# DLRM tower: gram tile double-buffered with one doubled scratch write per block, one-hot id loads streamed from the scalar queue, three-batch one-hot ring, output stored tile by tile

A Trainium2 kernel in raw Bass, reviewed for correctness before it was run.

## The reference

~~~python
import numpy as np
import jax
import jax.numpy as jnp
def _softmax(x, axis=-1):
    return jax.nn.softmax(x, axis=axis)
def _gelu(x):
    return jax.nn.gelu(x, approximate=True)
def _silu(x):
    return jax.nn.silu(x)
def _sigmoid(x):
    return jax.nn.sigmoid(x)
def _layernorm(x, axis=-1, eps=1e-05):
    m = jnp.mean(x, axis=axis, keepdims=True)
    v = jnp.var(x, axis=axis, keepdims=True)
    return (x - m) / jnp.sqrt(v + eps)
def _scatter_add(tgt, idx, src, axis=0):
    return tgt.at[idx].add(src)
def _segment_sum(src, seg, n):
    return jax.ops.segment_sum(src, seg, n)
kernel_name = 'mk_dlrm_tower_d1_rec_r8_3bea3f'
def setup_inputs(seed: int=0):
    np.random.seed(seed)
    _w = jnp.asarray
    def _rec_inputs():
        import jax
        import jax.numpy as jnp
        _tk = jax.random.key(seed)
        ids = jnp.stack([jax.random.randint(jax.random.fold_in(_tk, 200 + f), (2048,), 0, v, jnp.int32) for f, v in enumerate([12500, 125000, 1250, 12500, 12500, 12500, 1250, 12500, 1250, 12500, 1000, 1250, 12500, 1250, 1000, 1250, 12500, 1000, 1000, 1000, 1000, 1250, 1250, 1250, 1000, 1000])], axis=1)
        tbl_0 = 0.05 * jax.random.normal(jax.random.fold_in(_tk, 500 + 0), (12500, 128), jnp.float32)
        tbl_1 = 0.05 * jax.random.normal(jax.random.fold_in(_tk, 500 + 1), (125000, 128), jnp.float32)
        tbl_2 = 0.05 * jax.random.normal(jax.random.fold_in(_tk, 500 + 2), (1250, 128), jnp.float32)
        tbl_3 = 0.05 * jax.random.normal(jax.random.fold_in(_tk, 500 + 3), (12500, 128), jnp.float32)
        tbl_4 = 0.05 * jax.random.normal(jax.random.fold_in(_tk, 500 + 4), (12500, 128), jnp.float32)
        tbl_5 = 0.05 * jax.random.normal(jax.random.fold_in(_tk, 500 + 5), (12500, 128), jnp.float32)
        tbl_6 = 0.05 * jax.random.normal(jax.random.fold_in(_tk, 500 + 6), (1250, 128), jnp.float32)
        tbl_7 = 0.05 * jax.random.normal(jax.random.fold_in(_tk, 500 + 7), (12500, 128), jnp.float32)
        tbl_8 = 0.05 * jax.random.normal(jax.random.fold_in(_tk, 500 + 8), (1250, 128), jnp.float32)
        tbl_9 = 0.05 * jax.random.normal(jax.random.fold_in(_tk, 500 + 9), (12500, 128), jnp.float32)
        tbl_10 = 0.05 * jax.random.normal(jax.random.fold_in(_tk, 500 + 10), (1000, 128), jnp.float32)
        tbl_11 = 0.05 * jax.random.normal(jax.random.fold_in(_tk, 500 + 11), (1250, 128), jnp.float32)
        tbl_12 = 0.05 * jax.random.normal(jax.random.fold_in(_tk, 500 + 12), (12500, 128), jnp.float32)
        tbl_13 = 0.05 * jax.random.normal(jax.random.fold_in(_tk, 500 + 13), (1250, 128), jnp.float32)
        tbl_14 = 0.05 * jax.random.normal(jax.random.fold_in(_tk, 500 + 14), (1000, 128), jnp.float32)
        tbl_15 = 0.05 * jax.random.normal(jax.random.fold_in(_tk, 500 + 15), (1250, 128), jnp.float32)
        tbl_16 = 0.05 * jax.random.normal(jax.random.fold_in(_tk, 500 + 16), (12500, 128), jnp.float32)
        tbl_17 = 0.05 * jax.random.normal(jax.random.fold_in(_tk, 500 + 17), (1000, 128), jnp.float32)
        tbl_18 = 0.05 * jax.random.normal(jax.random.fold_in(_tk, 500 + 18), (1000, 128), jnp.float32)
        tbl_19 = 0.05 * jax.random.normal(jax.random.fold_in(_tk, 500 + 19), (1000, 128), jnp.float32)
        tbl_20 = 0.05 * jax.random.normal(jax.random.fold_in(_tk, 500 + 20), (1000, 128), jnp.float32)
        tbl_21 = 0.05 * jax.random.normal(jax.random.fold_in(_tk, 500 + 21), (1250, 128), jnp.float32)
        tbl_22 = 0.05 * jax.random.normal(jax.random.fold_in(_tk, 500 + 22), (1250, 128), jnp.float32)
        tbl_23 = 0.05 * jax.random.normal(jax.random.fold_in(_tk, 500 + 23), (1250, 128), jnp.float32)
        tbl_24 = 0.05 * jax.random.normal(jax.random.fold_in(_tk, 500 + 24), (1000, 128), jnp.float32)
        tbl_25 = 0.05 * jax.random.normal(jax.random.fold_in(_tk, 500 + 25), (1000, 128), jnp.float32)
        _rk = jax.random.fold_in(_tk, 7)
        r_dense_features = -0.000520686 + 1.00062 * jax.random.normal(jax.random.fold_in(_rk, 101), (2048, 128), jnp.float32)
        W_top1 = 0.0405887 * jax.random.normal(jax.random.fold_in(_tk, 801), (607, 512), jnp.float32)
        W_top2 = 0.0441942 * jax.random.normal(jax.random.fold_in(_tk, 802), (512, 256), jnp.float32)
        W_top3 = 0.0625 * jax.random.normal(jax.random.fold_in(_tk, 803), (256, 1), jnp.float32)
        b_top1 = jnp.zeros((512,), jnp.float32)
        b_top2 = jnp.zeros((256,), jnp.float32)
        return (r_dense_features, ids, tbl_0, tbl_1, tbl_2, tbl_3, tbl_4, tbl_5, tbl_6, tbl_7, tbl_8, tbl_9, tbl_10, tbl_11, tbl_12, tbl_13, tbl_14, tbl_15, tbl_16, tbl_17, tbl_18, tbl_19, tbl_20, tbl_21, tbl_22, tbl_23, tbl_24, tbl_25, W_top1, b_top1, W_top2, b_top2, W_top3)
    r_dense_features, ids, tbl_0, tbl_1, tbl_2, tbl_3, tbl_4, tbl_5, tbl_6, tbl_7, tbl_8, tbl_9, tbl_10, tbl_11, tbl_12, tbl_13, tbl_14, tbl_15, tbl_16, tbl_17, tbl_18, tbl_19, tbl_20, tbl_21, tbl_22, tbl_23, tbl_24, tbl_25, W_top1, b_top1, W_top2, b_top2, W_top3 = _rec_inputs()
    def _L0_rec_setup():
        import jax, jax.numpy as jnp
        import numpy as np
        F = 26
        B, D = (2048, 128)
        _IU0, _IU1 = np.triu_indices(F + 1, k=1)
        _IU0 = jnp.asarray(_IU0)
        _IU1 = jnp.asarray(_IU1)
        key = jax.random.key(seed)
        k1, k2 = jax.random.split(key)
        dense_features = jax.random.normal(k1, (B, D), dtype=jnp.float32)
        sparse_features = jax.random.normal(k2, (B, F, D), dtype=jnp.float32)
        return {'dense_features': dense_features, 'sparse_features': sparse_features}
    _L0_rec_all = _L0_rec_setup()
    _L0_rec_in = {k: v for k, v in _L0_rec_all.items() if k in ()}
    del _L0_rec_all
    return {'r_dense_features': r_dense_features, 'ids': ids, 'tbl_0': tbl_0, 'tbl_1': tbl_1, 'tbl_2': tbl_2, 'tbl_3': tbl_3, 'tbl_4': tbl_4, 'tbl_5': tbl_5, 'tbl_6': tbl_6, 'tbl_7': tbl_7, 'tbl_8': tbl_8, 'tbl_9': tbl_9, 'tbl_10': tbl_10, 'tbl_11': tbl_11, 'tbl_12': tbl_12, 'tbl_13': tbl_13, 'tbl_14': tbl_14, 'tbl_15': tbl_15, 'tbl_16': tbl_16, 'tbl_17': tbl_17, 'tbl_18': tbl_18, 'tbl_19': tbl_19, 'tbl_20': tbl_20, 'tbl_21': tbl_21, 'tbl_22': tbl_22, 'tbl_23': tbl_23, 'tbl_24': tbl_24, 'tbl_25': tbl_25, 'W_top1': W_top1, 'b_top1': b_top1, 'W_top2': W_top2, 'b_top2': b_top2, 'W_top3': W_top3}
def reference(r_dense_features, ids, tbl_0, tbl_1, tbl_2, tbl_3, tbl_4, tbl_5, tbl_6, tbl_7, tbl_8, tbl_9, tbl_10, tbl_11, tbl_12, tbl_13, tbl_14, tbl_15, tbl_16, tbl_17, tbl_18, tbl_19, tbl_20, tbl_21, tbl_22, tbl_23, tbl_24, tbl_25, W_top1, b_top1, W_top2, b_top2, W_top3):
    import jax
    import jax.numpy as jnp
    def _L0_rec_ref(dense_features, sparse_features):
        import jax, jax.numpy as jnp
        import numpy as np
        F = 26
        B, D = (2048, 128)
        _IU0, _IU1 = np.triu_indices(F + 1, k=1)
        _IU0 = jnp.asarray(_IU0)
        _IU1 = jnp.asarray(_IU1)
        combined = jnp.concatenate([dense_features[:, None, :], sparse_features], axis=1)
        interactions = jnp.einsum('bfd,bgd->bfg', combined, combined)
        interactions_flat = interactions[:, _IU0, _IU1]
        return jnp.concatenate([dense_features, interactions_flat], axis=1)
    e = jnp.stack([tbl_0[ids[:, 0]], tbl_1[ids[:, 1]], tbl_2[ids[:, 2]], tbl_3[ids[:, 3]], tbl_4[ids[:, 4]], tbl_5[ids[:, 5]], tbl_6[ids[:, 6]], tbl_7[ids[:, 7]], tbl_8[ids[:, 8]], tbl_9[ids[:, 9]], tbl_10[ids[:, 10]], tbl_11[ids[:, 11]], tbl_12[ids[:, 12]], tbl_13[ids[:, 13]], tbl_14[ids[:, 14]], tbl_15[ids[:, 15]], tbl_16[ids[:, 16]], tbl_17[ids[:, 17]], tbl_18[ids[:, 18]], tbl_19[ids[:, 19]], tbl_20[ids[:, 20]], tbl_21[ids[:, 21]], tbl_22[ids[:, 22]], tbl_23[ids[:, 23]], tbl_24[ids[:, 24]], tbl_25[ids[:, 25]]], axis=1)
    z = _L0_rec_ref(r_dense_features, e)
    z = z.reshape(z.shape[0], -1)
    h = jnp.concatenate([z, r_dense_features], axis=1)
    h = jnp.maximum(h @ W_top1 + b_top1, 0.0)
    h = jnp.maximum(h @ W_top2 + b_top2, 0.0)
    y = h @ W_top3
    return y
_drawn_inputs = setup_inputs
def setup_inputs(seed=0):
    import zlib
    import numpy as np
    out = dict(_drawn_inputs(seed))
    spreads = {'b_top1': (0.0, 0.1), 'b_top2': (0.0, 0.1)}
    factors = {}
    for name, (base, spread) in spreads.items():
        noise = np.random.default_rng([zlib.crc32(name.encode()), seed]).standard_normal(out[name].shape)
        drawn = base * np.exp(spread * noise) if base else spread * noise
        out[name] = jnp.asarray(drawn.astype(out[name].dtype))
    for name, factor in factors.items():
        out[name] = (out[name] * factor).astype(out[name].dtype)
    return out
~~~

## The kernel before

This version passed the check below.

~~~python
import numpy as np
import concourse.bass as bass
import concourse.mybir as mybir
from contextlib import ExitStack
FP32 = mybir.dt.float32
FP32R = mybir.dt.float32r
INT32 = mybir.dt.int32
UINT32 = mybir.dt.uint32
ALU = mybir.AluOpType
ACT = mybir.ActivationFunctionType
BATCH, D = 2048, 128
TABLE_ROWS = [12500, 125000, 1250, 12500, 12500, 12500, 1250, 12500, 1250, 12500, 1000, 1250, 12500,
              1250, 1000, 1250, 12500, 1000, 1000, 1000, 1000, 1250, 1250, 1250, 1000, 1000]
N_TABLES = len(TABLE_ROWS)
HID1, HID2 = 512, 256
ONEHOT_ROWS = 1000
ONEHOT = [f for f in range(N_TABLES) if TABLE_ROWS[f] == ONEHOT_ROWS][:7]
GATHERED = [f for f in range(N_TABLES) if f not in ONEHOT]
NO, NG = len(ONEHOT), len(GATHERED)
F = 1 + N_TABLES
ORDER = [0] + [1 + f for f in GATHERED] + [1 + f for f in ONEHOT]
TILE = 128
TILES = BATCH // TILE
SC = 4
SUPERS = TILES // SC
SCB = SC * TILE
S4 = 4
GRP = TILE // S4
KROWS = 125
KT = ONEHOT_ROWS // KROWS
HALF = F // 2
JEXT = F + HALF
PI = 9
NP3 = F // PI
PAIRS = PI * HALF
TRF = 4
NTR = -(-NG // TRF)
Q_L1, Q_L2, Q_L3 = 3, 5, 7
GPB = 4
NGR = GRP // GPB
RING = 4
BATCH_OH = RING // 2
BATCHES = KT // BATCH_OH
def dlrm_tower(nc, dense_t, idx_rows, ids_onehot, tables, w_dense, w_pairs, b1, w2, b2, w3, out):
    ctx = ExitStack()
    with ctx:
        def sb(name, shape, dt=FP32):
            return ctx.enter_context(nc.sbuf_tensor(name, shape, dt))
        def ps(name, shape):
            return ctx.enter_context(nc.psum_tensor(name, shape, FP32))
        def sem(name):
            return ctx.enter_context(nc.semaphore(name))
        rows = sb("rows", [128, SC, NG, D])
        idx_all = sb("idx_all", [128, TILES * NG], INT32)
        idx = sb("idx", [128, SC, NG], INT32)
        feat = sb("feat", [128, 2, GRP, S4, F])
        picked = sb("picked", [128, NO, SCB])
        tab_hi = sb("tab_hi", [KROWS, NO, KT, D], FP32R)
        tab_lo = sb("tab_lo", [KROWS, NO, KT, D], FP32R)
        ids_bc = sb("ids_bc", [KROWS, NO, SCB], INT32)
        onehot = sb("onehot", [KROWS, RING, SCB], FP32R)
        row_int = sb("row_int", [KROWS, KT], INT32)
        row_no = sb("row_no", [KROWS, KT])
        gram = sb("gram", [S4 * F, S4 * F, GRP])
        pairs = sb("pairs", [PAIRS, 2, NP3, TILE])
        dense = sb("dense", [128, BATCH])
        wd = feat[:, 1].rearrange("p g s f -> p (g s f)")[:, 0:2 * HID1].rearrange("p (h n) -> p h n", h=2)
        wds = sb("wds", [128, HID1])
        wp = sb("wp", [PAIRS, NP3, HID1])
        w2s = sb("w2s", [128, HID1 // 128, HID2])
        w3s = sb("w3s", [128, HID2 // 128])
        b1s = sb("b1s", [128, HID1 // 128])
        b2s = sb("b2s", [128, HID2 // 128])
        h1 = sb("h1", [128, HID1 // 128, TILE])
        h2 = sb("h2", [128, HID2 // 128, TILE])
        y = sb("y", [1, BATCH])
        ident = sb("ident", [128, 128])
        scratch = [nc.dram_tensor(f"gram_scratch{p}", [S4, (F + 1) * JEXT * GRP], FP32, kind="Internal").ap()
                   for p in range(2)]
        ps_tr = ps("ps_tr", [128, 2, 512])
        ps_gr = ps("ps_gr", [128, 2, 512])
        ps_oh = ps("ps_oh", [128, 2, 512])
        ps_l1 = ps("ps_l1", [128, 512])
        ps_l2 = ps("ps_l2", [128, 512])
        idx_in = sem("idx_in")
        tile_begun = sem("tile_begun")
        idx_set = sem("idx_set")
        rows_in = [sem(f"rows_in{t}") for t in range(SC)]
        tab_in = [sem(f"tab_in{n}") for n in range(4)]
        tab_h = sem("tab_h")
        tab_l = sem("tab_l")
        ids_in = sem("ids_in")
        w_in = sem("w_in")
        dense_in = sem("dense_in")
        rowno_i = sem("rowno_i")
        rowno_f = sem("rowno_f")
        ident0 = sem("ident0")
        ident1 = sem("ident1")
        wds_ok = sem("wds_ok")
        oh_set = sem("oh_set")
        oh_used = sem("oh_used")
        pick_sb = sem("pick_sb")
        tr_ps = sem("tr_ps")
        tr_sb = [sem("tr_sb_act"), sem("tr_sb_dve")]
        side = sem("side")
        gr_ps = sem("gr_ps")
        gr_sb = [sem("gr_sb_act"), sem("gr_sb_dve")]
        scr_in = sem("scr_in")
        pairs_in = [sem("pairs_in0"), sem("pairs_in1")]
        l1_ps = sem("l1_ps")
        l1_sb = sem("l1_sb")
        l2_ps = sem("l2_ps")
        l2_sb = sem("l2_sb")
        l3_ps = sem("l3_ps")
        y_sb = sem("y_sb")
        y_out = sem("y_out")
        W_IN = 16 * 6
        SCRW = 16 * 2 * S4
        PRW = 16 * NP3 * S4
        def fills(par, n):
            return (n + 1 - par) // 2
        def tr_copy(t, j):
            n = min(TRF, NG - TRF * j)
            f0 = 1 + TRF * j
            return (feat[:, t % 2, :, :, f0:f0 + n].rearrange("d g s f -> d f s g"),
                    ps_tr[:, (NTR * t + j) % 2, 0:n * TILE].rearrange("d (f s g) -> d f s g", f=n, s=S4))
        def gr_copy(q):
            return (gram[:, :, GPB * q:GPB * q + GPB],
                    ps_gr[0:S4 * F, q % 2, 0:GPB * S4 * F].rearrange("p (g c) -> p c g", g=GPB))
        block = ctx.enter_context(nc.Block())
        @block.sync
        def _(sp):
            def load_ids(k):
                sp.dma_start(ids_bc[:], ids_onehot[:, bass.ds(k * SCB, SCB)].unsqueeze(0)
                             .to_broadcast([KROWS, NO, SCB])).then_inc(ids_in, 16)
            sp.dma_start(idx_all[:], idx_rows).then_inc(idx_in, 16)
            load_ids(0)
            for n in range(NO):
                if n >= 4:
                    sp.wait_ge(tab_l, n - 3)
                sp.dma_start(rows[0:KROWS, 2 + n % 2, 8 * (n // 2 % 2):8 * (n // 2 % 2) + 8, :],
                             tables[ONEHOT[n]].rearrange("(p k) d -> p k d", k=KT)).then_inc(tab_in[n % 4], 16)
            sp.dma_start(dense[:], dense_t).then_inc(dense_in, 16)
            def superchunk(k, first, last):
                for t in range(SC):
                    tile = SC * k + t
                    n_gram = sp.compute_val(NGR // 2 * (tile + 1))
                    n_back = sp.compute_val(PRW * (2 * k + t // 2))
                    n_scratch = sp.compute_val(SCRW * (tile + 1))
                    n_layer1 = None if first and t < 2 else sp.compute_val(tile - 1)
                    if t == SC - 1 and not last:
                        sp.wait_ge(oh_set, BATCHES * NO * (k + 1))
                        load_ids(k + 1)
                    sp.wait_ge(gr_sb[0], n_gram)
                    sp.wait_ge(gr_sb[1], n_gram)
                    if not (first and t < 2):
                        sp.wait_ge(l1_ps, n_layer1)
                        sp.wait_ge(pairs_in[t % 2], n_back)
                    for s in range(S4):
                        block_s = gram[F * s:F * s + F, F * s:F * s + F, :]
                        to = scratch[t % 2][s, 0:F * JEXT * GRP].rearrange("(i j g) -> i j g", i=F, j=JEXT)
                        sp.dma_start(to[:, 0:F, :], block_s).then_inc(scr_in, 16)
                        sp.dma_start(to[F - HALF:F, F:JEXT, :],
                                     gram[F * s + F - HALF:F * s + F, F * s:F * s + HALF, :]).then_inc(scr_in, 16)
                    sp.wait_ge(scr_in, n_scratch)
                    for a in range(NP3):
                        for s in range(S4):
                            at = (a * PI * (JEXT + 1) + 1) * GRP
                            skew = scratch[t % 2][s, at:at + PI * (JEXT + 1) * GRP].rearrange(
                                "(i k g) -> i k g", i=PI, k=JEXT + 1)[:, 0:HALF, :]
                            sp.dma_start(pairs[:, t % 2, a, GRP * s:GRP * s + GRP], skew).then_inc(pairs_in[t % 2], 16)
            superchunk(0, True, False)
            with sp.Fori(1, SUPERS - 1) as k:
                superchunk(k, False, False)
            superchunk(SUPERS - 1, False, True)
            sp.wait_ge(y_sb, TILES)
            sp.dma_start(out.rearrange("b o -> o b"), y[:]).then_inc(y_out, 16)
            sp.wait_ge(y_out, 16)
        @block.gpsimd
        def _(pool):
            def superchunk(k, first):
                for t in range(SC):
                    tile = SC * k + t
                    if not first:
                        pool.wait_ge(tr_ps, NTR * (tile - SC + 1))
                    nc.gpsimd.tensor_copy(idx[:, t, :], idx_all[:, bass.ds(tile * NG, NG)]).then_inc(idx_set, 1)
                    pool.wait_ge(idx_set, tile + 1)
                    pool.sem_inc(tile_begun, 1)
                    if first and t == 2:
                        pool.wait_ge(tab_l, NO)
                    for n, f in enumerate(GATHERED):
                        pool.indirect_dma_start(
                            out=rows[:, t, n, :], out_offset=None, in_=tables[f],
                            in_offset=bass.IndirectOffsetOnAxis(ap=idx[:, t, n:n + 1].bitcast(UINT32), axis=0),
                        ).then_inc(rows_in[t], 16)
            nc.gpsimd.iota(row_int[:], pattern=[[1, KT]], base=0, channel_multiplier=KT).then_inc(rowno_i, 1)
            nc.gpsimd.memset(ident[:], 0.0).then_inc(ident0, 1)
            pool.wait_ge(ident0, 1)
            nc.gpsimd.affine_select(out=ident[:], in_=ident[:], compare_op=ALU.not_equal, fill=1.0, base=0,
                                    pattern=[[-1, 128]], channel_multiplier=1).then_inc(ident1, 1)
            pool.wait_ge(idx_in, 16)
            superchunk(0, True)
            with pool.Fori(1, SUPERS) as k:
                superchunk(k, False)
        @block.scalar
        def _(act):
            for n in range(NO):
                act.wait_ge(tab_in[n % 4], 16 * (n // 4 + 1))
                act.copy(tab_hi[:, n], rows[0:KROWS, 2 + n % 2, 8 * (n // 2 % 2):8 * (n // 2 % 2) + 8, :]).then_inc(tab_h, 1)
            act.dma_start(wd, w_dense.rearrange("(h p) n -> p h n", h=2)).then_inc(w_in, 16)
            act.dma_start(wp[:], w_pairs.rearrange("(a p) n -> p a n", a=NP3)).then_inc(w_in, 16)
            act.dma_start(w2s[:], w2.rearrange("(c p) n -> p c n", p=128)).then_inc(w_in, 16)
            with nc.allow_non_contiguous_dma(reason="a few columns"):
                act.dma_start(w3s[:], w3.rearrange("(c p) o -> p (c o)", p=128)).then_inc(w_in, 16)
                act.dma_start(b1s[:], b1.rearrange("(c p) -> p c", p=128)).then_inc(w_in, 16)
                act.dma_start(b2s[:], b2.rearrange("(c p) -> p c", p=128)).then_inc(w_in, 16)
            act.wait_ge(w_in, W_IN)
            def pick_out(k, first, n):
                act.wait_ge(oh_used, BATCHES * (NO * k + n + 1))
                if n == 0 and not first:
                    act.wait_ge(side, 2 * SC * k)
                act.copy(picked[:, n, :], ps_oh[:, n % 2, :]).then_inc(pick_sb, 1)
            def transposed(k, first, t, j):
                if (NTR * t + j) % 2 == 0:
                    if j < 2 and not (first and t < 2):
                        act.wait_ge(gr_ps, NGR * (SC * k + t - 1))
                    act.wait_ge(tr_ps, NTR * (SC * k + t) + j + 1)
                    act.copy(*tr_copy(t, j)).then_inc(tr_sb[0], 1)
            def relu1(tile):
                for c in range(HID1 // 128):
                    if c == 0:
                        act.wait_ge(l1_ps, tile + 1)
                    act.activation(h1[:, c, :], ps_l1[:, c * TILE:(c + 1) * TILE], ACT.Relu,
                                   bias=b1s[:, c:c + 1]).then_inc(l1_sb, 1)
            def superchunk(k, first):
                for n in range(NO):
                    pick_out(k, first, n)
                    if not first and n >= NO - NTR:
                        transposed(k, first, 0, n - (NO - NTR))
                if first:
                    for j in range(NTR):
                        transposed(k, first, 0, j)
                    act.wait_ge(wds_ok, 1)
                for t in range(SC):
                    tile = SC * k + t
                    for q in range(NGR):
                        if q % 2 == 0:
                            if q == 0 and not (first and t == 0):
                                act.wait_ge(scr_in, SCRW * tile)
                            act.wait_ge(gr_ps, NGR * tile + q + 1)
                            act.copy(*gr_copy(q)).then_inc(gr_sb[0], 1)
                        if t < SC - 1 and q < NTR:
                            transposed(k, first, t + 1, q)
                        if q == Q_L1 and not (first and t < 2):
                            relu1(tile - 2)
            superchunk(0, True)
            with act.Fori(1, SUPERS) as k:
                superchunk(k, False)
            relu1(TILES - 2)
            relu1(TILES - 1)
        @block.vector
        def _(dve):
            dve.wait_ge(rowno_i, 1)
            nc.vector.tensor_copy(row_no[:], row_int[:]).then_inc(rowno_f, 1)
            dve.wait_ge(rowno_f, 1)
            def split_table(n):
                dve.wait_ge(tab_h, n + 1)
                nc.vector.tensor_tensor(tab_lo[:, n], rows[0:KROWS, 2 + n % 2, 8 * (n // 2 % 2):8 * (n // 2 % 2) + 8, :],
                                        tab_hi[:, n].bitcast(FP32), ALU.subtract).then_inc(tab_l, 1)
            def make_onehots(k, first, n):
                for h in range(BATCHES):
                    m = n * BATCHES + h
                    if not (first and m < 2):
                        dve.wait_ge(oh_used, NO * BATCHES * k + m - 1)
                    for i in range(BATCH_OH):
                        kt = h * BATCH_OH + i
                        last = nc.vector.tensor_scalar(onehot[:, kt % RING, :], ids_bc[:, n, :],
                                                       row_no[:, kt:kt + 1], None, ALU.is_equal)
                    last.then_inc(oh_set, 1)
            def relu2(tile):
                for c in range(HID2 // 128):
                    if c == 0:
                        dve.wait_ge(l2_ps, tile + 1)
                    nc.vector.tensor_scalar(h2[:, c, :], ps_l2[:, c * TILE:(c + 1) * TILE], b2s[:, c:c + 1], 0.0,
                                            ALU.add, ALU.max).then_inc(l2_sb, 1)
            def take_y(tile):
                dve.wait_ge(l3_ps, tile + 1)
                nc.vector.tensor_copy(y[:, bass.ds(tile * TILE, TILE)],
                                      ps_l2[0:1, HID2:HID2 + TILE]).then_inc(y_sb, 1)
            def side_features(k, first, t):
                if not (first and t < 2):
                    dve.wait_ge(gr_ps, NGR * (SC * k + t - 1))
                nc.vector.tensor_copy(feat[:, t % 2, :, :, 0].rearrange("d g s -> d s g"),
                                      dense[:, bass.ds((SC * k + t) * TILE, TILE)].rearrange("d (s g) -> d s g", s=S4)
                                      ).then_inc(side, 1)
                if t == 0:
                    dve.wait_ge(pick_sb, NO * (k + 1))
                nc.vector.tensor_copy(feat[:, t % 2, :, :, 1 + NG:F].rearrange("d g s f -> d f s g"),
                                      picked[:, :, t * TILE:(t + 1) * TILE].rearrange("d f (s g) -> d f s g", s=S4)
                                      ).then_inc(side, 1)
            def transposed(k, first, t, j):
                if (NTR * t + j) % 2 == 1:
                    if j < 2 and not (first and t < 2):
                        dve.wait_ge(gr_ps, NGR * (SC * k + t - 1))
                    dve.wait_ge(tr_ps, NTR * (SC * k + t) + j + 1)
                    nc.vector.tensor_copy(*tr_copy(t, j)).then_inc(tr_sb[1], 1)
            def superchunk(k, first):
                dve.wait_ge(ids_in, 16 * (k + 1))
                for n in range(NO):
                    if first:
                        split_table(n)
                    make_onehots(k, first, n)
                    if not first and n >= NO - NTR:
                        transposed(k, first, 0, n - (NO - NTR))
                if first:
                    dve.wait_ge(w_in, W_IN)
                    nc.vector.tensor_tensor(wds[:], wd[:, 0], wd[:, 1], ALU.add).then_inc(wds_ok, 1)
                    for j in range(NTR):
                        transposed(k, first, 0, j)
                    dve.wait_ge(dense_in, 16)
                side_features(k, first, 0)
                for t in range(SC):
                    tile = SC * k + t
                    if t < SC - 1:
                        side_features(k, first, t + 1)
                    for q in range(NGR):
                        if q % 2 == 1:
                            if q == 1 and not (first and t == 0):
                                dve.wait_ge(scr_in, SCRW * tile)
                            dve.wait_ge(gr_ps, NGR * tile + q + 1)
                            nc.vector.tensor_copy(*gr_copy(q)).then_inc(gr_sb[1], 1)
                        if t < SC - 1 and q < NTR:
                            transposed(k, first, t + 1, q)
                        if q == Q_L2 and not (first and t < 2):
                            relu2(tile - 2)
                    if not (first and t < 2):
                        take_y(tile - 2)
            superchunk(0, True)
            with dve.Fori(1, SUPERS) as k:
                superchunk(k, False)
            for tile in range(TILES - 2, TILES):
                relu2(tile)
                take_y(tile)
        @block.tensor
        def _(pe):
            def pick(k, first, n):
                if n >= 2:
                    pe.wait_ge(pick_sb, NO * k + n - 1)
                elif not first:
                    pe.wait_ge(pick_sb, NO * k)
                if first:
                    pe.wait_ge(tab_l, n + 1)
                for h in range(BATCHES):
                    pe.wait_ge(oh_set, BATCHES * (NO * k + n) + h + 1)
                    for i in range(BATCH_OH):
                        kt = h * BATCH_OH + i
                        pe.matmul(ps_oh[:, n % 2, :], tab_hi[:, n, kt, :], onehot[:, kt % RING, :],
                                  start=(kt == 0), stop=False)
                        last = pe.matmul(ps_oh[:, n % 2, :], tab_lo[:, n, kt, :], onehot[:, kt % RING, :],
                                         start=False, stop=(kt == KT - 1))
                    last.then_inc(oh_used, 1)
            def transposes(k, first, t, j):
                if j == 0:
                    pe.wait_ge(rows_in[t], 16 * NG * (k + 1))
                n = NTR * t + j
                if not (first and n < 2):
                    pe.wait_ge(tr_sb[n % 2], (NTR * SC // 2) * k + fills(n % 2, n))
                for i in range(min(TRF, NG - TRF * j)):
                    last = pe.transpose(ps_tr[:, n % 2, i * TILE:(i + 1) * TILE], rows[:, t, TRF * j + i, :], ident[:])
                last.then_inc(tr_ps, 1)
            def interactions(k, first, t, q):
                tile = SC * k + t
                if q == 0:
                    done = NTR * (t + 1)
                    pe.wait_ge(tr_sb[0], (NTR * SC // 2) * k + fills(0, done))
                    pe.wait_ge(tr_sb[1], (NTR * SC // 2) * k + fills(1, done))
                    pe.wait_ge(side, 2 * (tile + 1))
                if not (first and t == 0 and q < 2):
                    pe.wait_ge(gr_sb[q % 2], NGR // 2 * tile + q // 2)
                for i in range(GPB):
                    four = feat[:, t % 2, q * GPB + i].rearrange("d s f -> d (s f)")
                    last = pe.matmul(ps_gr[0:S4 * F, q % 2, i * S4 * F:(i + 1) * S4 * F], four, four,
                                     start=True, stop=True)
                last.then_inc(gr_ps, 1)
            def layer1(tile, par, n_par):
                pe.wait_ge(pairs_in[par], PRW * n_par)
                for c in range(HID1 // 128):
                    cols = slice(c * 128, (c + 1) * 128)
                    to = ps_l1[:, cols]
                    pe.matmul(to, wds[:, cols], dense[:, bass.ds(tile * TILE, TILE)], start=True, stop=False)
                    for a in range(NP3):
                        last = pe.matmul(to, wp[:, a, cols], pairs[:, par, a, :], start=False, stop=(a == NP3 - 1))
                last.then_inc(l1_ps, 1)
            def layer2(tile):
                pe.wait_ge(l1_sb, HID1 // 128 * (tile + 1))
                for m in range(HID2 // 128):
                    for c in range(HID1 // 128):
                        last = pe.matmul(ps_l2[:, m * TILE:(m + 1) * TILE], w2s[:, c, m * 128:(m + 1) * 128], h1[:, c, :],
                                         start=(c == 0), stop=(c == HID1 // 128 - 1))
                last.then_inc(l2_ps, 1)
            def layer3(tile):
                pe.wait_ge(l2_sb, HID2 // 128 * (tile + 1))
                for m in range(HID2 // 128):
                    last = pe.matmul(ps_l2[0:1, HID2:HID2 + TILE], w3s[:, m:m + 1], h2[:, m, :],
                                     start=(m == 0), stop=(m == HID2 // 128 - 1))
                last.then_inc(l3_ps, 1)
            def superchunk(k, first):
                for n in range(NO):
                    pick(k, first, n)
                    if not first and n >= NO - NTR:
                        transposes(k, first, 0, n - (NO - NTR))
                if first:
                    for j in range(NTR):
                        transposes(k, first, 0, j)
                for t in range(SC):
                    tile = SC * k + t
                    mlp = not (first and t < 2)
                    for q in range(NGR):
                        interactions(k, first, t, q)
                        if t < SC - 1 and q < NTR:
                            transposes(k, first, t + 1, q)
                        if mlp and q == Q_L1:
                            if first and t == 2:
                                pe.wait_ge(w_in, W_IN)
                                pe.wait_ge(wds_ok, 1)
                            else:
                                pe.wait_ge(l1_sb, HID1 // 128 * (tile - 2))
                            layer1(tile - 2, t % 2, 2 * k + t // 2)
                        if mlp and q == Q_L2:
                            if not (first and t == 2):
                                pe.wait_ge(y_sb, tile - 2)
                            layer2(tile - 2)
                        if mlp and q == Q_L3:
                            layer3(tile - 2)
            pe.wait_ge(ident1, 1)
            superchunk(0, True)
            with pe.Fori(1, SUPERS) as k:
                superchunk(k, False)
            for tile in range(TILES - 2, TILES):
                pe.wait_ge(l1_sb, HID1 // 128 * tile)
                layer1(tile, tile % 2, tile // 2 + 1)
                pe.wait_ge(y_sb, tile)
                layer2(tile)
                layer3(tile)
def kernel(**inputs):
    import concourse.bacc as bacc
    from concourse.bass_utils import run_bass_kernel_spmd
    a = {n: np.asarray(v) for n, v in inputs.items()}
    pair_row = np.zeros((F, F), np.int64)
    i0, i1 = np.triu_indices(F, k=1)
    pair_row[i0, i1] = D + np.arange(len(i0))
    order = []
    for i in range(F):
        for k in range(1, HALF + 1):
            i_ref, j_ref = ORDER[i], ORDER[(i + k) % F]
            order.append(pair_row[min(i_ref, j_ref), max(i_ref, j_ref)])
    w1 = a["W_top1"]
    n_pairs = len(order)
    arrays = {
        "dense_t": a["r_dense_features"].T,
        "idx_rows": a["ids"][:, GATHERED].reshape(TILES, TILE, NG).transpose(1, 0, 2).reshape(TILE, TILES * NG),
        "ids_onehot": a["ids"][:, ONEHOT].T,
        "w_dense": np.concatenate([w1[:D], w1[D + n_pairs:]]),
        "w_pairs": w1[np.array(order)],
        "b1": a["b_top1"], "w2": a["W_top2"], "b2": a["b_top2"], "w3": a["W_top3"],
    }
    arrays.update({f"tbl_{f}": a[f"tbl_{f}"] for f in range(N_TABLES)})
    arrays = {n: np.ascontiguousarray(v) for n, v in arrays.items()}
    nc = bacc.Bacc("TRN2", target_bir_lowering=False, num_devices=1)
    ap = {n: nc.dram_tensor(n, v.shape, mybir.dt.from_np(v.dtype), kind="ExternalInput").ap() for n, v in arrays.items()}
    out = nc.dram_tensor("y_out", (BATCH, 1), FP32, kind="ExternalOutput").ap()
    dlrm_tower(nc, ap["dense_t"], ap["idx_rows"], ap["ids_onehot"], [ap[f"tbl_{f}"] for f in range(N_TABLES)],
               ap["w_dense"], ap["w_pairs"], ap["b1"], ap["w2"], ap["b2"], ap["w3"], out)
    r = run_bass_kernel_spmd(nc, [arrays], core_ids=[0])
    return r.results[0]["y_out"]
~~~

## The change

The change loosens the coupling between the engines and the DMA round trip of the interaction matrix. `gram` gets two halves, so tile T is evacuated while tile T-1 is still being written out. Each block then goes to DRAM in one DMA that writes every row twice, which gives the skewed read its wrap-around. Space comes from holding only two features' ids at a time, loaded on the scalar queue as the one-hots consume them, and from a two-slot `y` stored per tile. The one-hot ring grows to three batches, and the last three table splits interleave with the first picks.

~~~diff
--- before.py
+++ after.py
@@ -28,19 +28,19 @@
 GRP = TILE // S4
 KROWS = 125
 KT = ONEHOT_ROWS // KROWS
 HALF = F // 2
-JEXT = F + HALF
+JEXT = 2 * F
 PI = 9
 NP3 = F // PI
 PAIRS = PI * HALF
 TRF = 4
 NTR = -(-NG // TRF)
 Q_L1, Q_L2, Q_L3 = 3, 5, 7
 GPB = 4
 NGR = GRP // GPB
-RING = 4
-BATCH_OH = RING // 2
+BATCH_OH = 2
+RING = 3
 BATCHES = KT // BATCH_OH
 def dlrm_tower(nc, dense_t, idx_rows, ids_onehot, tables, w_dense, w_pairs, b1, w2, b2, w3, out):
     ctx = ExitStack()
     with ctx:
@@ -56,13 +56,13 @@
         feat = sb("feat", [128, 2, GRP, S4, F])
         picked = sb("picked", [128, NO, SCB])
         tab_hi = sb("tab_hi", [KROWS, NO, KT, D], FP32R)
         tab_lo = sb("tab_lo", [KROWS, NO, KT, D], FP32R)
-        ids_bc = sb("ids_bc", [KROWS, NO, SCB], INT32)
-        onehot = sb("onehot", [KROWS, RING, SCB], FP32R)
+        ids_bc = sb("ids_bc", [KROWS, 2, SCB], INT32)
+        onehot = sb("onehot", [KROWS, RING * BATCH_OH, SCB], FP32R)
         row_int = sb("row_int", [KROWS, KT], INT32)
         row_no = sb("row_no", [KROWS, KT])
-        gram = sb("gram", [S4 * F, S4 * F, GRP])
+        gram = sb("gram", [S4 * F, 2, S4 * F, GRP])
         pairs = sb("pairs", [PAIRS, 2, NP3, TILE])
         dense = sb("dense", [128, BATCH])
         wd = feat[:, 1].rearrange("p g s f -> p (g s f)")[:, 0:2 * HID1].rearrange("p (h n) -> p h n", h=2)
         wds = sb("wds", [128, HID1])
@@ -72,9 +72,9 @@
         b1s = sb("b1s", [128, HID1 // 128])
         b2s = sb("b2s", [128, HID2 // 128])
         h1 = sb("h1", [128, HID1 // 128, TILE])
         h2 = sb("h2", [128, HID2 // 128, TILE])
-        y = sb("y", [1, BATCH])
+        y = sb("y", [1, 2, TILE])
         ident = sb("ident", [128, 128])
         scratch = [nc.dram_tensor(f"gram_scratch{p}", [S4, (F + 1) * JEXT * GRP], FP32, kind="Internal").ap()
                    for p in range(2)]
         ps_tr = ps("ps_tr", [128, 2, 512])
@@ -88,9 +88,9 @@
         rows_in = [sem(f"rows_in{t}") for t in range(SC)]
         tab_in = [sem(f"tab_in{n}") for n in range(4)]
         tab_h = sem("tab_h")
         tab_l = sem("tab_l")
-        ids_in = sem("ids_in")
+        ids_in = [sem("ids_in0"), sem("ids_in1")]
         w_in = sem("w_in")
         dense_in = sem("dense_in")
         rowno_i = sem("rowno_i")
         rowno_f = sem("rowno_f")
@@ -112,71 +112,68 @@
         l2_ps = sem("l2_ps")
         l2_sb = sem("l2_sb")
         l3_ps = sem("l3_ps")
         y_sb = sem("y_sb")
-        y_out = sem("y_out")
+        y_out = [sem("y_out0"), sem("y_out1")]
         W_IN = 16 * 6
-        SCRW = 16 * 2 * S4
+        SCRW = 16 * S4
         PRW = 16 * NP3 * S4
         def fills(par, n):
             return (n + 1 - par) // 2
         def tr_copy(t, j):
             n = min(TRF, NG - TRF * j)
             f0 = 1 + TRF * j
             return (feat[:, t % 2, :, :, f0:f0 + n].rearrange("d g s f -> d f s g"),
                     ps_tr[:, (NTR * t + j) % 2, 0:n * TILE].rearrange("d (f s g) -> d f s g", f=n, s=S4))
-        def gr_copy(q):
-            return (gram[:, :, GPB * q:GPB * q + GPB],
+        def gr_copy(t, q):
+            return (gram[:, t % 2, :, GPB * q:GPB * q + GPB],
                     ps_gr[0:S4 * F, q % 2, 0:GPB * S4 * F].rearrange("p (g c) -> p c g", g=GPB))
         block = ctx.enter_context(nc.Block())
         @block.sync
         def _(sp):
-            def load_ids(k):
-                sp.dma_start(ids_bc[:], ids_onehot[:, bass.ds(k * SCB, SCB)].unsqueeze(0)
-                             .to_broadcast([KROWS, NO, SCB])).then_inc(ids_in, 16)
             sp.dma_start(idx_all[:], idx_rows).then_inc(idx_in, 16)
-            load_ids(0)
             for n in range(NO):
                 if n >= 4:
                     sp.wait_ge(tab_l, n - 3)
                 sp.dma_start(rows[0:KROWS, 2 + n % 2, 8 * (n // 2 % 2):8 * (n // 2 % 2) + 8, :],
                              tables[ONEHOT[n]].rearrange("(p k) d -> p k d", k=KT)).then_inc(tab_in[n % 4], 16)
             sp.dma_start(dense[:], dense_t).then_inc(dense_in, 16)
-            def superchunk(k, first, last):
+            def store_y(tile, par):
+                sp.dma_start(out[bass.ds(tile * TILE, TILE), :].rearrange("b o -> o b"), y[:, par, :]).then_inc(y_out[par], 16)
+            def superchunk(k, first):
                 for t in range(SC):
                     tile = SC * k + t
                     n_gram = sp.compute_val(NGR // 2 * (tile + 1))
                     n_back = sp.compute_val(PRW * (2 * k + t // 2))
                     n_scratch = sp.compute_val(SCRW * (tile + 1))
                     n_layer1 = None if first and t < 2 else sp.compute_val(tile - 1)
-                    if t == SC - 1 and not last:
-                        sp.wait_ge(oh_set, BATCHES * NO * (k + 1))
-                        load_ids(k + 1)
                     sp.wait_ge(gr_sb[0], n_gram)
                     sp.wait_ge(gr_sb[1], n_gram)
                     if not (first and t < 2):
                         sp.wait_ge(l1_ps, n_layer1)
                         sp.wait_ge(pairs_in[t % 2], n_back)
                     for s in range(S4):
-                        block_s = gram[F * s:F * s + F, F * s:F * s + F, :]
-                        to = scratch[t % 2][s, 0:F * JEXT * GRP].rearrange("(i j g) -> i j g", i=F, j=JEXT)
-                        sp.dma_start(to[:, 0:F, :], block_s).then_inc(scr_in, 16)
-                        sp.dma_start(to[F - HALF:F, F:JEXT, :],
-                                     gram[F * s + F - HALF:F * s + F, F * s:F * s + HALF, :]).then_inc(scr_in, 16)
+                        block_s = gram[F * s:F * s + F, t % 2, F * s:F * s + F, :].rearrange("i j g -> i (j g)")
+                        to = scratch[t % 2][s, 0:F * JEXT * GRP].rearrange("(i r c) -> i r c", i=F, r=2)
+                        sp.dma_start(to, block_s.unsqueeze(1).to_broadcast([F, 2, F * GRP])).then_inc(scr_in, 16)
                     sp.wait_ge(scr_in, n_scratch)
                     for a in range(NP3):
                         for s in range(S4):
                             at = (a * PI * (JEXT + 1) + 1) * GRP
                             skew = scratch[t % 2][s, at:at + PI * (JEXT + 1) * GRP].rearrange(
                                 "(i k g) -> i k g", i=PI, k=JEXT + 1)[:, 0:HALF, :]
                             sp.dma_start(pairs[:, t % 2, a, GRP * s:GRP * s + GRP], skew).then_inc(pairs_in[t % 2], 16)
-            superchunk(0, True, False)
-            with sp.Fori(1, SUPERS - 1) as k:
-                superchunk(k, False, False)
-            superchunk(SUPERS - 1, False, True)
-            sp.wait_ge(y_sb, TILES)
-            sp.dma_start(out.rearrange("b o -> o b"), y[:]).then_inc(y_out, 16)
-            sp.wait_ge(y_out, 16)
+                    if not (first and t < 2):
+                        sp.wait_ge(y_sb, n_layer1)
+                        store_y(tile - 2, t % 2)
+            superchunk(0, True)
+            with sp.Fori(1, SUPERS) as k:
+                superchunk(k, False)
+            for tile in range(TILES - 2, TILES):
+                sp.wait_ge(y_sb, tile + 1)
+                store_y(tile, tile % 2)
+            for par in range(2):
+                sp.wait_ge(y_out[par], 16 * TILES // 2)
         @block.gpsimd
         def _(pool):
             def superchunk(k, first):
                 for t in range(SC):
@@ -203,19 +200,16 @@
             with pool.Fori(1, SUPERS) as k:
                 superchunk(k, False)
         @block.scalar
         def _(act):
-            for n in range(NO):
+            def load_ids(k, n):
+                act.dma_start(ids_bc[:, n % 2, :], ids_onehot[n, bass.ds(k * SCB, SCB)].unsqueeze(0)
+                              .to_broadcast([KROWS, SCB])).then_inc(ids_in[n % 2], 16)
+            load_ids(0, 0)
+            load_ids(0, 1)
+            def high_part(n):
                 act.wait_ge(tab_in[n % 4], 16 * (n // 4 + 1))
                 act.copy(tab_hi[:, n], rows[0:KROWS, 2 + n % 2, 8 * (n // 2 % 2):8 * (n // 2 % 2) + 8, :]).then_inc(tab_h, 1)
-            act.dma_start(wd, w_dense.rearrange("(h p) n -> p h n", h=2)).then_inc(w_in, 16)
-            act.dma_start(wp[:], w_pairs.rearrange("(a p) n -> p a n", a=NP3)).then_inc(w_in, 16)
-            act.dma_start(w2s[:], w2.rearrange("(c p) n -> p c n", p=128)).then_inc(w_in, 16)
-            with nc.allow_non_contiguous_dma(reason="a few columns"):
-                act.dma_start(w3s[:], w3.rearrange("(c p) o -> p (c o)", p=128)).then_inc(w_in, 16)
-                act.dma_start(b1s[:], b1.rearrange("(c p) -> p c", p=128)).then_inc(w_in, 16)
-                act.dma_start(b2s[:], b2.rearrange("(c p) -> p c", p=128)).then_inc(w_in, 16)
-            act.wait_ge(w_in, W_IN)
             def pick_out(k, first, n):
                 act.wait_ge(oh_used, BATCHES * (NO * k + n + 1))
                 if n == 0 and not first:
                     act.wait_ge(side, 2 * SC * k)
@@ -231,32 +225,51 @@
                     if c == 0:
                         act.wait_ge(l1_ps, tile + 1)
                     act.activation(h1[:, c, :], ps_l1[:, c * TILE:(c + 1) * TILE], ACT.Relu,
                                    bias=b1s[:, c:c + 1]).then_inc(l1_sb, 1)
-            def superchunk(k, first):
+            def superchunk(k, first, last):
                 for n in range(NO):
+                    if n + 2 < NO or not last:
+                        act.wait_ge(oh_set, BATCHES * (NO * k + n + 1))
+                        if n + 2 < NO:
+                            load_ids(k, n + 2)
+                        else:
+                            load_ids(k + 1, n % 2)
                     pick_out(k, first, n)
+                    if first and n + 4 < NO:
+                        high_part(n + 4)
                     if not first and n >= NO - NTR:
                         transposed(k, first, 0, n - (NO - NTR))
                 if first:
                     for j in range(NTR):
                         transposed(k, first, 0, j)
+                    act.wait_ge(w_in, W_IN)
                     act.wait_ge(wds_ok, 1)
                 for t in range(SC):
                     tile = SC * k + t
                     for q in range(NGR):
                         if q % 2 == 0:
-                            if q == 0 and not (first and t == 0):
-                                act.wait_ge(scr_in, SCRW * tile)
+                            if q == 0 and not (first and t < 2):
+                                act.wait_ge(scr_in, SCRW * (tile - 1))
                             act.wait_ge(gr_ps, NGR * tile + q + 1)
-                            act.copy(*gr_copy(q)).then_inc(gr_sb[0], 1)
+                            act.copy(*gr_copy(t, q)).then_inc(gr_sb[0], 1)
                         if t < SC - 1 and q < NTR:
                             transposed(k, first, t + 1, q)
                         if q == Q_L1 and not (first and t < 2):
                             relu1(tile - 2)
-            superchunk(0, True)
-            with act.Fori(1, SUPERS) as k:
-                superchunk(k, False)
+            for n in range(4):
+                high_part(n)
+            act.dma_start(wd, w_dense.rearrange("(h p) n -> p h n", h=2)).then_inc(w_in, 16)
+            act.dma_start(wp[:], w_pairs.rearrange("(a p) n -> p a n", a=NP3)).then_inc(w_in, 16)
+            act.dma_start(w2s[:], w2.rearrange("(c p) n -> p c n", p=128)).then_inc(w_in, 16)
+            with nc.allow_non_contiguous_dma(reason="a few columns"):
+                act.dma_start(w3s[:], w3.rearrange("(c p) o -> p (c o)", p=128)).then_inc(w_in, 16)
+                act.dma_start(b1s[:], b1.rearrange("(c p) -> p c", p=128)).then_inc(w_in, 16)
+                act.dma_start(b2s[:], b2.rearrange("(c p) -> p c", p=128)).then_inc(w_in, 16)
+            superchunk(0, True, False)
+            with act.Fori(1, SUPERS - 1) as k:
+                superchunk(k, False, False)
+            superchunk(SUPERS - 1, False, True)
             relu1(TILES - 2)
             relu1(TILES - 1)
         @block.vector
         def _(dve):
@@ -267,27 +280,29 @@
                 dve.wait_ge(tab_h, n + 1)
                 nc.vector.tensor_tensor(tab_lo[:, n], rows[0:KROWS, 2 + n % 2, 8 * (n // 2 % 2):8 * (n // 2 % 2) + 8, :],
                                         tab_hi[:, n].bitcast(FP32), ALU.subtract).then_inc(tab_l, 1)
             def make_onehots(k, first, n):
+                dve.wait_ge(ids_in[n % 2], 16 * ((NO + 1 - n % 2) // 2 * k + n // 2 + 1))
                 for h in range(BATCHES):
                     m = n * BATCHES + h
-                    if not (first and m < 2):
-                        dve.wait_ge(oh_used, NO * BATCHES * k + m - 1)
+                    if m >= RING:
+                        dve.wait_ge(oh_used, NO * BATCHES * k + m + 1 - RING)
+                    elif not first:
+                        dve.wait_ge(oh_used, NO * BATCHES * k)
                     for i in range(BATCH_OH):
                         kt = h * BATCH_OH + i
-                        last = nc.vector.tensor_scalar(onehot[:, kt % RING, :], ids_bc[:, n, :],
+                        last = nc.vector.tensor_scalar(onehot[:, m % RING * BATCH_OH + i, :], ids_bc[:, n % 2, :],
                                                        row_no[:, kt:kt + 1], None, ALU.is_equal)
                     last.then_inc(oh_set, 1)
             def relu2(tile):
                 for c in range(HID2 // 128):
                     if c == 0:
                         dve.wait_ge(l2_ps, tile + 1)
                     nc.vector.tensor_scalar(h2[:, c, :], ps_l2[:, c * TILE:(c + 1) * TILE], b2s[:, c:c + 1], 0.0,
                                             ALU.add, ALU.max).then_inc(l2_sb, 1)
-            def take_y(tile):
+            def take_y(tile, par):
                 dve.wait_ge(l3_ps, tile + 1)
-                nc.vector.tensor_copy(y[:, bass.ds(tile * TILE, TILE)],
-                                      ps_l2[0:1, HID2:HID2 + TILE]).then_inc(y_sb, 1)
+                nc.vector.tensor_copy(y[:, par, :], ps_l2[0:1, HID2:HID2 + TILE]).then_inc(y_sb, 1)
             def side_features(k, first, t):
                 if not (first and t < 2):
                     dve.wait_ge(gr_ps, NGR * (SC * k + t - 1))
                 nc.vector.tensor_copy(feat[:, t % 2, :, :, 0].rearrange("d g s -> d s g"),
@@ -304,9 +319,8 @@
                         dve.wait_ge(gr_ps, NGR * (SC * k + t - 1))
                     dve.wait_ge(tr_ps, NTR * (SC * k + t) + j + 1)
                     nc.vector.tensor_copy(*tr_copy(t, j)).then_inc(tr_sb[1], 1)
             def superchunk(k, first):
-                dve.wait_ge(ids_in, 16 * (k + 1))
                 for n in range(NO):
                     if first:
                         split_table(n)
                     make_onehots(k, first, n)
@@ -324,24 +338,27 @@
                     if t < SC - 1:
                         side_features(k, first, t + 1)
                     for q in range(NGR):
                         if q % 2 == 1:
-                            if q == 1 and not (first and t == 0):
-                                dve.wait_ge(scr_in, SCRW * tile)
+                            if q == 1 and not (first and t < 2):
+                                dve.wait_ge(scr_in, SCRW * (tile - 1))
                             dve.wait_ge(gr_ps, NGR * tile + q + 1)
-                            nc.vector.tensor_copy(*gr_copy(q)).then_inc(gr_sb[1], 1)
+                            nc.vector.tensor_copy(*gr_copy(t, q)).then_inc(gr_sb[1], 1)
                         if t < SC - 1 and q < NTR:
                             transposed(k, first, t + 1, q)
                         if q == Q_L2 and not (first and t < 2):
                             relu2(tile - 2)
                     if not (first and t < 2):
-                        take_y(tile - 2)
+                        if not first:
+                            dve.wait_ge(y_out[t % 2], 16 * (2 * k + t // 2 - 1))
+                        take_y(tile - 2, t % 2)
             superchunk(0, True)
             with dve.Fori(1, SUPERS) as k:
                 superchunk(k, False)
             for tile in range(TILES - 2, TILES):
                 relu2(tile)
-                take_y(tile)
+                dve.wait_ge(y_out[tile % 2], 16 * (tile // 2))
+                take_y(tile, tile % 2)
         @block.tensor
         def _(pe):
             def pick(k, first, n):
                 if n >= 2:
@@ -352,12 +369,12 @@
                     pe.wait_ge(tab_l, n + 1)
                 for h in range(BATCHES):
                     pe.wait_ge(oh_set, BATCHES * (NO * k + n) + h + 1)
                     for i in range(BATCH_OH):
-                        kt = h * BATCH_OH + i
-                        pe.matmul(ps_oh[:, n % 2, :], tab_hi[:, n, kt, :], onehot[:, kt % RING, :],
+                        kt, m = h * BATCH_OH + i, n * BATCHES + h
+                        pe.matmul(ps_oh[:, n % 2, :], tab_hi[:, n, kt, :], onehot[:, m % RING * BATCH_OH + i, :],
                                   start=(kt == 0), stop=False)
-                        last = pe.matmul(ps_oh[:, n % 2, :], tab_lo[:, n, kt, :], onehot[:, kt % RING, :],
+                        last = pe.matmul(ps_oh[:, n % 2, :], tab_lo[:, n, kt, :], onehot[:, m % RING * BATCH_OH + i, :],
                                          start=False, stop=(kt == KT - 1))
                     last.then_inc(oh_used, 1)
             def transposes(k, first, t, j):
                 if j == 0:
~~~

## The check

The check is the build for the chip, then a run in the instruction-level simulator with its race detector on. The run must end, and the outputs must be finite and agree with the reference within bounds. The ways it can end:

A. it passes
B. a data race: two accesses to the same memory (SBUF, PSUM or DRAM) that nothing orders, a PSUM bank conflict among them
C. a semaphore race: a wait that different increments can meet, or an increment or clear that is not ordered with a wait and can change what the wait sees
D. deadlock or hang: instructions wait on each other for ever, whether the build finds the cycle, the simulator stops, or the run times out
E. NaN or inf turns up in an output or on the way
F. wrong values: finite, but they differ from the reference by more than the check allows
G. a read of memory that was never written or still holds another tile's data, or an access out of bounds
H. the build refuses the kernel: no space, an operand or instruction that the hardware rules do not allow, or a check of the builder such as low-precision accumulation
I. the chip stops the program with an error

## The review, before the run

**`gram`.** Tile T writes half `t % 2`, and SC is even, so the half follows the tile's parity. The last reader of that half is the scratch write of T-2. ACT waits at q 0 and DVE at q 1 on `scr_in, SCRW * (tile - 1)`, skipping only T = 0 and 1. SCRW is now 16·4 for four DMAs per tile. SP waits on `n_scratch` before the next tile's writes, so no later DMA can supply those counts. SP reads `gram` only after both `gr_sb` semaphores reach 4(T+1).

**Scratch layout.** JEXT is 54, and `(i r c)` is 27·2·864 = 46656 = F·JEXT·GRP. Merging `j g` is legal because j steps 32 elements. The skew reads row i, column i+1+k, at most 26+1+12 = 39 < 54, and columns 27 to 53 repeat 0 to 26. The pair (i, (i+1+k) mod 27) matches the host's order. The last slice ends at 1486·32, inside 1512·32. The last element read is 26·54+39 = 1443 < 1458 in g-blocks, so everything read was written. Rewriting scratch still waits on `pairs_in[t % 2]`.

**`ids_bc`.** Slot n%2 receives feature n+2 after `oh_set` reaches 4(7k+n+1), when every one-hot of feature n is finished. At n=5 ACT loads (k+1, 1) and at n=6 it loads (k+1, 0), both into the slot just freed. Each superchunk makes 4 even and 3 odd loads, which `(NO + 1 - n % 2) // 2` reproduces. Feature 1 of k=1 is the fourth odd load: 3+0+1. Each semaphore has one load in flight, since `oh_set` implies that DVE saw the previous one. The last superchunk skips its two prefetches.

**`onehot`.** The slot is m%3. For m ≥ 3 DVE waits for 28k+m-2 uses, so batch m-3 is consumed. At a superchunk's start it waits for 28k, which covers 28 not being a multiple of 3. PE uses the same index expression.

**`y`.** `take_y(T-2)` waits for 2k+t//2-1 stores of its parity, exactly the earlier same-parity tiles. Tiles 14 and 15 wait for 7. SP stores after `y_sb` reaches T-1, and at the end waits for 8 stores on each semaphore.

**Deadlock, start-up.** Four `high_part` calls come first. `high_part(4..6)` follow pick_out 0 to 2. DVE needs `tab_h` 5 only after one-hots 0 to 3, while table load 4 needs only `tab_l` 1. One-hot batch 3 needs one use by PE, and PE already has `tab_l` 1. Feature 2's ids need only the one-hots of feature 0.

**Deadlock, steady state.** SP holds at `y_sb` ≥ T-1, which needs layer3(T-2) inside tile T. That needs the pairs of T-2, issued two SP trips earlier. For their `gram` copies ACT and DVE in tile T+1 need from SP only the scratch writes of T-1, and the pairs of T-1 and the store of `y` for T-3, which `relu1` and `take_y` there need, are issued in that same SP trip, so no cycle forms.

**Weights.** `wd` lies in `feat[:, 1]`. ACT waits on `w_in` and `wds_ok` before its first copy there, and before the first `relu1` reads `b1s`. The transposes ahead of that wait write `feat[:, 0]`. DVE and PE keep their own `w_in` waits.

**PSUM.** The eight banks are unchanged, and each reuse still has its `gr_sb`, `tr_sb`, `pick_sb`, `l1_sb` or `y_sb` wait.

**Least trusted: SBUF space.** `gram` adds 13824 bytes and `onehot` 4096. `ids_bc` gives back 10240 and `y` 7168. The total goes from 211536 to 212048 bytes per partition. The Trainium skill's SBUF page puts trn2's usable space at about 208 KiB, or 212992 bytes, so roughly 900 remain before padding of small tensors. The build should accept it.

**New operand forms.** The step-0 middle dimension is on a DMA source, which may repeat. The dynamic DRAM slices stay in bounds: ids end at 2048, and stores in the loop end at row 1792. Numerics are unchanged.

A 0.87, B 0.03, C 0.01, D 0.02, E 0.005, F 0.015, G 0.01, H 0.035, I 0.005

Forecast: A

## The result

The version passed the check.

## An earlier try

An earlier version of this change failed with a semaphore race:

~~~text
SemaphoreRace: DVE (I-1807) waits for semaphore $141 y_out >= 16, which can be met by SP (I-124) (incremented it to 16) and also by SP (I-147) (incremented it to 32): on hardware the wait may pass after either.
~~~

From that version to this one:

~~~diff
--- before.py
+++ after.py
@@ -113,7 +113,7 @@
         l2_sb = sem("l2_sb")
         l3_ps = sem("l3_ps")
         y_sb = sem("y_sb")
-        y_out = sem("y_out")
+        y_out = [sem("y_out0"), sem("y_out1")]
         W_IN = 16 * 6
         SCRW = 16 * S4
         PRW = 16 * NP3 * S4
@@ -138,7 +138,7 @@
                              tables[ONEHOT[n]].rearrange("(p k) d -> p k d", k=KT)).then_inc(tab_in[n % 4], 16)
             sp.dma_start(dense[:], dense_t).then_inc(dense_in, 16)
             def store_y(tile, par):
-                sp.dma_start(out[bass.ds(tile * TILE, TILE), :].rearrange("b o -> o b"), y[:, par, :]).then_inc(y_out, 16)
+                sp.dma_start(out[bass.ds(tile * TILE, TILE), :].rearrange("b o -> o b"), y[:, par, :]).then_inc(y_out[par], 16)
             def superchunk(k, first):
                 for t in range(SC):
                     tile = SC * k + t
@@ -171,7 +171,8 @@
             for tile in range(TILES - 2, TILES):
                 sp.wait_ge(y_sb, tile + 1)
                 store_y(tile, tile % 2)
-            sp.wait_ge(y_out, 16 * TILES)
+            for par in range(2):
+                sp.wait_ge(y_out[par], 16 * TILES // 2)
         @block.gpsimd
         def _(pool):
             def superchunk(k, first):
@@ -347,15 +348,15 @@
                         if q == Q_L2 and not (first and t < 2):
                             relu2(tile - 2)
                     if not (first and t < 2):
-                        if not (first and t == 2 or first and t == 3):
-                            dve.wait_ge(y_out, 16 * (tile - 3))
+                        if not first:
+                            dve.wait_ge(y_out[t % 2], 16 * (2 * k + t // 2 - 1))
                         take_y(tile - 2, t % 2)
             superchunk(0, True)
             with dve.Fori(1, SUPERS) as k:
                 superchunk(k, False)
             for tile in range(TILES - 2, TILES):
                 relu2(tile)
-                dve.wait_ge(y_out, 16 * (tile - 1))
+                dve.wait_ge(y_out[tile % 2], 16 * (tile // 2))
                 take_y(tile, tile % 2)
         @block.tensor
         def _(pe):
~~~

## Which parts matter

Each of these was run through the same check:

- the change without its part at lines 144 to 178 (from `def superchunk(k, first, last):`) of the kernel before: was refused by the build ("IndexError: slice (Some(0), Some(27), None) for dimension 1 is out of range [0, 2] for [108, 2, 108, 32] /   line 488, in kernel: dlrm_tower(nc, ap["dense_t"], ap["idx_rows"], ap["ids_onehot"], [ap[f"tbl_{f}"] for f in range(N_TABLES)], /   line 131, in dlrm_tower: @block.sync")

## Why

**`y` and its stores: the earlier try decides.** The earlier try had the same two slots of `y` but one semaphore `y_out`. DVE waited for `16 * (tile - 3)`, which is 16 at tile 4. The number was right: one store had to be finished, that of tile 0. It still failed, because the tool reported a second SP increment, to 32, that could also meet the wait.

Counted out, the first two stores are those of tiles 0 and 1, issued in SP's trips 2 and 3. The store of tile 1 does not wait for the store of tile 0; the last of its waits is for `y_sb` to reach 2, which `take_y(1)` gives in DVE's tile 3, before DVE's wait in tile 4. Both stores could therefore be in flight. The Trainium skill's "DMA: Bandwidth & Descriptors" page says why this matters: engines finish independently, so early increments of a later DMA can fill an earlier one's count. It advises one semaphore per in-flight slot.

The passing version has `y_out = [sem("y_out0"), sem("y_out1")]` and waits with `dve.wait_ge(y_out[t % 2], 16 * (2 * k + t // 2 - 1))`. For tile 4 that is 16 on `y_out[0]`, which only the store of tile 0 can have raised. The next store of that parity, tile 2, waits at `sp.wait_ge(y_sb, n_layer1)` for `take_y(2)`, which DVE runs only after this wait. The loop closes, and each semaphore has at most one store in flight. The tail waits for 16·7 and SP ends on 16·8 per parity.

**`gram`.** Tile T writes half `t % 2`, last read by the scratch writes of T-2. ACT and DVE wait for `SCRW * (tile - 1)`, the total after T-2. All four writes of a tile share `scr_in`, but each wait asks for the whole tile's sum, and SP's `sp.wait_ge(scr_in, n_scratch)` keeps the next tile's writes back. A wait one tile lower would let the copy overwrite a half still being read (not run).

**Scratch.** `JEXT = 2 * F` makes a row of 54 blocks, two copies of 27. The skewed read reaches column 26+1+12 = 39, so each wrapped column finds its copy. The source repeats through a zero step, while the destination names each element once.

**`ids_bc`.** The load of feature n+2 follows `oh_set` for feature n, which DVE reached only after its wait on `ids_in[n % 2]`. One load per semaphore is in flight. Four even and three odd loads per superchunk match `(NO + 1 - n % 2) // 2`.

**`onehot`.** A superchunk has 28 batches, not a multiple of three. Its batch 0 takes slot 0, which batch 27 of the superchunk before also used (27 % 3 = 0). The `elif not first` wait for `NO * BATCHES * k` covers that. Carrying `m + 1 - RING` back to m = 0 would ask for 28k-2, two batches too few (not run).

**Space.** The named SBUF tensors add to 212048 bytes per partition, and the build accepted them. The margin that the allocator really had is not printed.

**What is not settled.** The run with SP's part left out stopped in the build with an `IndexError` on the new `gram` shape. It shows only that SP's slices must follow the shape; it tests no ordering. Apart from the `y_out` split, the claims above rest on reading the code and on the pass. Whether the change is faster is not shown.

## On a chip

No run on a chip is shown, so agreement there and any gain in speed remain open. The stores of `y` and the loads of ids now match the rule in the Trainium skill's "DMA: Bandwidth & Descriptors" page of one semaphore per in-flight slot. By the code, four scratch writes and twelve skewed reads per tile still share one semaphore each, but every wait asks for the sum of the whole group, and SP issues the next group on that semaphore only after that sum.

## The review in hindsight

The forecast was right. What decided it was pairing each reused buffer with its last reader and counting the waits: `SCRW * (tile - 1)` against four writes per tile, 28k against a ring of three, and four even against three odd loads of ids.

There is one real gap, in the paragraph on `y`. It says that DVE waits for "exactly the earlier same-parity tiles" and treats the matching count as the proof. The earlier try had a matching count too: `16 * (tile - 3)` is exactly the number of stores that must be finished, and it raced. The missing step was that no second store of one parity can be in flight, because SP's store waits for `y_sb`, which from `take_y(2)` on DVE raises only after its own `y_out` wait. The review quotes both halves without joining them, though it makes this very argument for `ids_bc`.

It gave the least trust to SBUF space and worked out 212048 bytes. That sum agrees with the declarations, and the build accepted it.

## What to carry to other kernels

When a buffer filled or drained by DMA becomes a ring, check more than the total of each wait: ask whether a later DMA on the same semaphore can be in flight before the wait has passed, issued without waiting for the DMAs that it counts. In the earlier try a wait with the right number failed for that reason, and one semaphore per slot of `y` removed the fault. Where several DMAs share a semaphore, check that the wait asks for the sum of the whole group and that the next group starts only after that sum. When a tensor gains a dimension, check every engine's slices of it; the refused build shows SP's old slices of `gram` failing on the new shape.
